# A change to a kernel

A Trainium2 kernel in raw Bass. Each change is traced through the code before it is run; then its result is given, and at the end why.

## The inputs

The reference program's inputs, by name, type and shape:

~~~text
x: float32 [32, 128, 256]
ctx_1024: float32 [32, 128, 256]
mask_BxSxS2_ff1: float32 [32, 128, 128]
L0_xattn_Wq: float32 [256, 256]
L0_xattn_bq: float32 [256]
L0_xattn_Wk: float32 [256, 256]
L0_xattn_bk: float32 [256]
L0_xattn_Wv: float32 [256, 256]
L0_xattn_bv: float32 [256]
L0_ffn_w1: float32 [1024, 256]
L0_ffn_b1: float32 [1024]
L0_ffn_w2: float32 [256, 1024]
L0_ffn_b2: float32 [256]
L1_xattn_Wq: float32 [256, 256]
L1_xattn_bq: float32 [256]
L1_xattn_Wk: float32 [256, 256]
L1_xattn_bk: float32 [256]
L1_xattn_Wv: float32 [256, 256]
L1_xattn_bv: float32 [256]
L1_xattn_Wo: float32 [256, 256]
L1_xattn_bo: float32 [256]
L1_ffn_router_w: float32 [8, 256]
L1_ffn_router_b: float32 [8]
L1_ffn_experts_inter: float32 [8, 256, 1024]
L1_ffn_experts_out: float32 [8, 1024, 256]
~~~

## The kernel

This version passes the check below. Parts that the changes do not touch are left out, as marked.

~~~python
from contextlib import ExitStack
import concourse.bass as bass
from concourse import mybir
F32 = mybir.dt.float32
F32R = mybir.dt.float32r
BF16 = mybir.dt.bfloat16
I32 = mybir.dt.int32
ALU = mybir.AluOpType
ACT = mybir.ActivationFunctionType
AX = mybir.AxisListType
P = 128
D = 256
KC = D // P
NH = 16
HD = D // NH
NI = 1024
IC = NI // P
NE = 8
B = 32
GB = 4
NG = B // GB
GT = GB * P
UH = 8
NU = GB * NH // UH
NT = 6
SR = NT * HD
EPS = 1e-5
MASKED = 10000.0
# ... lines 29 to 34 stand in the diff
WQ, WK, WV, WO = (0, 3), (1, 4), (2, 5), 6
def build(nc, x, ctxT, mask, wT, bq, bk, bv, bo, w1, w1T, b1, w2T, b2, rwT, rb, e1, e2, out):
# ... lines 37 to 44 left out
    with ctx:
        def sb(name, shape, dt=F32):
            return ctx.enter_context(nc.sbuf_tensor(name, shape, dt))
        def sem(name):
            return ctx.enter_context(nc.semaphore(name))
        w_hi = sb("w_hi", [P, 7, KC, D], F32R)
        w_lo = sb("w_lo", [P, 7, KC, D], F32R)
# ... lines 52 to 57 left out
        bv_sb = sb("bv_sb", [P, 2, D])
# ... lines 59 to 67 left out
        ones = sb("ones", [P, P])
        half = sb("half", [P, GB])
# ... lines 70 to 75 stand in the diff
        stats = sb("stats", [P, GB, 6])
        mv = sb("mv", [P, GB, 2])
# ... lines 78 to 81 left out
        xm_hi = sb("xm_hi", [P, KC, GT], F32R)
        xm_lo = sb("xm_lo", [P, KC, GT], F32R)
        c_raw = sb("c_raw", [P, KC, GT])
        c_hi = sb("c_hi", [P, KC, GT], F32R)
        c_lo = sb("c_lo", [P, KC, GT], F32R)
        pf = sb("pf", [P, KC, GT])
        parts = sb("parts", [P, 3, KC, GT], BF16)
        v_sb = sb("v_sb", [P, 2, GB, NH, HD + 1])
# ... lines 90 to 105 left out
        h_hi = sb("h_hi", [P, 3, GT], F32R)
        h_lo = sb("h_lo", [P, 3, GT], F32R)
        ew_raw = sb("ew_raw", [P, RING, 2 * D])
        ew_hi = sb("ew_hi", [P, RING, 2 * D], F32R)
        ew_lo = sb("ew_lo", [P, RING, 2 * D], F32R)
# ... lines 111 to 119 left out
        ps = ctx.enter_context(nc.psum_tensor("ps", [P, 8, 512], F32))
# ... lines 121 to 123 left out
        s_wload = [sem("s_wload_a"), sem("s_wload_b")]
# ... lines 125 to 127 left out
        s_whi = sem("s_weights_hi")
# ... lines 129 to 136 left out
        s_chi = sem("s_ctx_hi")
        s_clo = sem("s_ctx_lo")
        s_kvmm = sem("s_kv_products")
        s_vev = sem("s_v_evacuated")
        s_qmm = sem("s_q_products")
        s_pev = sem("s_projection_evacuated")
        s_ph = sem("s_part0")
# ... lines 144 to 146 left out
        s_scr = sem("s_parts_in_dram")
# ... lines 148 to 163 left out
        s_exp = sem("s_exp")
        s_pv = sem("s_pv")
# ... lines 166 to 184 left out
        s_fy = sem("s_ffn_scaled")
# ... lines 186 to 191 left out
        s_x3 = sem("s_x3")
# ... lines 193 to 199 left out
        s_ewhi = sem("s_expert_chunk_hi")
        s_ewlo = sem("s_expert_chunk_lo")
        s_m1 = sem("s_moe_up")
        s_mhhi = sem("s_moe_h_hi")
        s_mhlo = sem("s_moe_h_lo")
        s_m2 = sem("s_moe_down")
# ... lines 206 to 231 left out
        def count(value):
            return max(value, 0) if isinstance(value, int) else value
        def ln_index(stage, g):
            if stage == 3:
# ... lines 236 to 245 stand in the diff
            return 4 * g + 3 if isinstance(g, int) and g == NG - 1 else 4 * g + 4
        def ln_stats(dve, src, t):
# ... lines 248 to 276 left out
        def ln_scalar(act, t, hi):
            for c in range(KC):
                act.wait_ge(s_xtmm, KC * t + c + 1)
                act.activation(hi[:, c, :], ps[:, 6 + c, :], ACT.Copy).then_inc(s_xhi, 1)
        def split_products(pe, dst, l_hi, l_lo, r_hi, r_lo, n):
            terms = [(l, r) for c in range(n) for l, r in ((l_hi, r_hi), (l_hi, r_lo), (l_lo, r_hi))
                     for l, r in ((l(c), r(c)),)]
            for k, (l, r) in enumerate(terms):
                mm = pe.matmul(dst, l, r, start=(k == 0), stop=(k == len(terms) - 1))
            return mm
# ... lines 287 to 311 stand in the diff
            act.activation(c_hi[:], c_raw[:], ACT.Copy).then_inc(s_chi, 1)
# ... lines 313 to 326 stand in the diff
            for n in range(KC):
# ... lines 328 to 331 left out
                act.activation(pf[:, n, :], ps[:, n, :], ACT.Identity,
                               bias=bq_sb[:, l, n:n + 1], scale=QK_SCALE).then_inc(s_pev, 1)
        def q_tensor(pe, l, g, t):
            for c in range(KC):
                pe.wait_ge(s_xhi, KC * t + c + 1)
                for n in range(KC):
                    for w in (w_hi, w_lo):
                        pe.matmul(ps[:, n, :], w[:, WQ[l], c, n * P:(n + 1) * P], xT_hi[:, c, :],
                                  start=(c == 0 and w is w_hi), stop=False)
            pe.wait_ge(s_xlo, KC * t + KC)
            for n in range(KC):
                for c in range(KC):
# ... lines 344 to 353 stand in the diff
        def rest_pool(pool, p):
            pool.wait_ge(s_ph, p + 1)
            pool.tensor_tensor(pf[:], pf[:], parts[:, 0], ALU.subtract).then_inc(s_pr, 1)
        def part2_pool(pool, p):
            pool.wait_ge(s_pm, p + 1)
            pool.tensor_tensor(parts[:, 2], pf[:], parts[:, 1], ALU.subtract).then_inc(s_pl, 1)
        def v_vector(dve, l, g, batches):
            v = 2 * g + l
            for b in batches:
                dve.wait_ge(s_kvmm, 6 * v + KC + b + 1)
# ... lines 364 to 370 stand in the diff
            sp.wait_ge(s_pl, p + 1)
            sp.dma_start(scr.rearrange("t (c p) n -> p t c n", p=P), parts[:, :, :, :]).then_inc(s_scr, 16)
        def stack_load(sp, dst, scr, part_of, s, p, v, halves=(0, 1)):
            for hf_ in halves:
                if hf_ == 0:
                    sp.wait_ge(s_scr, 16 * (p + 1))
                cols = slice(hf_ * GT // 2, (hf_ + 1) * GT // 2)
                sp.wait_ge(s_stmm, count(NU * (v - 1) + NU // 2 * (hf_ + 1)))
                for j, part in enumerate(part_of):
                    sp.dma_start(dst[j * HD:(j + 1) * HD, :, cols],
                                 scr[part].rearrange("(h d) n -> d h n", d=HD)[:, :, cols]).then_inc(s[hf_], 16)
        def max_scores(pe, v, b, u, masked):
# ... lines 383 to 386 left out
            rows = slice(b * P, (b + 1) * P)
# ... lines 388 to 429 left out
        def transposed_out(pe, v, b):
            pe.wait_ge(s_pvc, GB * v + b + 1)
            pe.wait_ge(s_mtc, GB * v + min(b + 1 + AHEAD // 2, GB))
            pe.wait_ge(s_att, GB * v + b)
            for n in range(4):
                mm = pe.transpose(ps[:, 7, n * P:(n + 1) * P], pvs[:, b % 2, n * P:(n + 1) * P], ident[:])
            mm.then_inc(s_otmm, 1)
        def attention_products(pe, l, g, masked):
# ... lines 438 to 440 left out
            def scores_for_max(n):
                max_scores(pe, v, n // 2, n % 2, masked)
            def transposed_max(b):
                pe.wait_ge(s_mpk, GB * v + b + 1)
                pe.wait_ge(s_mtc, GB * v + b)
                if b == 0 and l == 0:
                    pe.wait_ge(s_wolo, KC * g)
                if b > AHEAD // 2:
                    pe.wait_ge(s_att, GB * v + b - AHEAD // 2)
                pe.transpose(ps_bf[0:2 * NH, 0:P], mpack[:, b % 2, :], identb[:]).then_inc(s_mtmm, 1)
            def shifted_scores(n):
                b, u = divmod(n, 2)
                j = NU * v + n
# ... lines 454 to 462 stand in the diff
                for k in range(UH):
# ... lines 464 to 471 left out
            def product_with_values(n):
                b, u = divmod(n, 2)
                pe.wait_ge(s_exp, NU * v + n + 1)
                if u == 0:
                    pe.wait_ge(s_pvc, GB * v + b)
                for k in range(UH):
                    h = UH * u + k
                    q = 32 * (h % 4)
# ... lines 480 to 490 stand in the diff
                    scores_for_max(n + AHEAD)
                if n + 1 < NU:
# ... lines 493 to 498 left out
        def attention_vector(dve, l, g, column=None):
            v = 2 * g + l
            def row_max(n):
                b, u = divmod(n, 2)
                for a in range(2):
                    dve.wait_ge(s_smm, 2 * (NU * v + n) + a + 1)
                    dve.tensor_reduce(mneg[:, b % 2, u * UH + 4 * a:u * UH + 4 * (a + 1)],
                                      ps[:, a, :].rearrange("p (h k) -> p h k", k=P),
                                      AX.X, ALU.max, negate=True).then_inc(s_max, 1)
                if u == 1:
                    dve.wait_ge(s_max, 2 * (NU * v + n + 1))
                    dve.wait_ge(s_mtmm, count(GB * v + b - 1))
                    dve.tensor_copy(mpack[:, b % 2, 0:NH], mneg[:, b % 2]).then_inc(s_mhi, 1)
                    dve.wait_ge(s_mhi, GB * v + b + 1)
                    dve.tensor_tensor(mpack[:, b % 2, NH:2 * NH], mneg[:, b % 2],
                                      mpack[:, b % 2, 0:NH], ALU.subtract).then_inc(s_mpk, 1)
            def normalise(b):
                dve.wait_ge(s_otmm, GB * v + b + 1)
                o = ps[:, 7, :].rearrange("p (h d) -> p h d", d=32)
                dve.reciprocal(rsum[:, b % 2, :], o[:, :, HD]).then_inc(s_rs, 1)
# ... lines 519 to 523 left out
                        dve.wait_ge(s_x1, GB * (g + 1))
# ... lines 525 to 534 stand in the diff
                if n % 2 == 0 and n > 0:
                    normalise(n // 2 - 1)
            normalise(GB - 1)
        def attention_scalar(act, l, g):
            v = 2 * g + l
            def max_copy(b):
                act.wait_ge(s_mtmm, GB * v + b + 1)
                act.wait_ge(s_mrow[b % 2], 32 * (2 * v + b // 2))
                act.activation(mrow[:, b % 2, :], ps_bf[0:2 * NH, 0:P], ACT.Copy).then_inc(s_mtc, 1)
            def exponential(n):
                j = NU * v + n
                act.wait_ge(s_stmm, j + 1)
                act.wait_ge(s_pv, count(j - 1))
                u = n % 2
                act.activation(prob[:, u, :], ps[:, 2 + 2 * u:4 + 2 * u, :], ACT.Exp).then_inc(s_exp, 1)
            def out_copy(b):
# ... lines 551 to 562 stand in the diff
                        max_copy((n + AHEAD) // 2)
        def attention_sync(sp, l, g):
            v = 2 * g + l
            for b in range(GB):
                sp.wait_ge(s_mtc, GB * v + b + 1)
# ... lines 568 to 576 stand in the diff
            dve.wait_ge(s_mask, 16 * (g + 1))
            dve.wait_ge(s_mflmm, g)
            dve.tensor_scalar(mdiff[:], mask_raw[:], 1.0, 0.0, ALU.not_equal, ALU.add,
                              accum_out=mcnt[:]).then_inc(s_mcnt, 1)
# ... lines 581 to 601 left out
        def ffn_tensor(pe, g, t):
# ... lines 603 to 607 left out
            def up(i):
                pe.wait_ge(s_gelu, IC * g + i - 1)
                up_part(i, xT_hi)
                up_part(i, xT_lo).then_inc(s_f1, 1)
            def down(i):
                for m, s in ((h_hi, s_fhi), (h_lo, s_flo)):
                    pe.wait_ge(s, IC * g + i + 1)
                    for b in range(GB):
                        mm = pe.matmul(ps[:, 2 + b // 2, (b % 2) * D:(b % 2 + 1) * D],
                                       m[:, i % 3, b * P:(b + 1) * P], sign2[:, i, :],
                                       start=(i == 0 and m is h_hi and b % 2 == 0),
                                       stop=(i == IC - 1 and m is h_lo), skip_group_check=True)
                mm.then_inc(s_f2, 1)
# ... lines 621 to 630 left out
        def ffn_scalar(act, g):
            for i in range(IC):
                act.wait_ge(s_f1, IC * g + i + 1)
                act.wait_ge(s_flo, count(IC * g + i - 1))
                if i == 0:
# ... lines 636 to 645 stand in the diff
                dve.wait_ge(s_fhi, n + 1)
                dve.tensor_tensor(h_lo[:, i % 3, :], hf[:, i % 2, :], h_hi[:, i % 3, :].bitcast(F32),
                                  ALU.subtract).then_inc(s_flo, 1)
# ... lines 649 to 651 left out
            for n in range(2):
                dve.tensor_tensor(y[:, 2 * n:2 * n + 2, :], ps[:, 2 + n, :].rearrange("p (b d) -> p b d", d=D),
                                  alpha2[:].unsqueeze(1).broadcast_to([P, 2, D]), ALU.mult).then_inc(s_fy, 1)
            for n in range(2):
                dve.wait_ge(s_fy, 2 * g + n + 1)
# ... lines 657 to 702 left out
        def router_tensor(pe, t):
            pe.wait_ge(s_xhi, KC * t + KC)
            pe.wait_ge(s_xlo, KC * t + KC)
            for b in range(GB):
                rows = slice(b * P, (b + 1) * P)
# ... lines 708 to 743 left out
        def expert_sync(sp, e, chunks):
            for i in chunks:
                n = IC * e + i
                r = i % RING
                if i >= RING:
                    sp.wait_ge(s_ewlo, n - RING + 1)
                sp.dma_start(ew_raw[:, r, 0:D].rearrange("p (c n) -> p c n", n=P), e1_c[e, i]).then_inc(s_ew[r], 16)
                sp.dma_start(ew_raw[:, r, D:2 * D], e2_c[e, i]).then_inc(s_ew[r], 16)
        def expert_split_scalar(act, e, i):
            n = IC * e + i
            r = i % RING
            act.wait_ge(s_ew[r], 32 * (2 * e + i // RING + 1))
            if i >= RING:
                act.wait_ge(s_m2, n - RING + 1)
            act.activation(ew_hi[:, r, :], ew_raw[:, r, :], ACT.Copy).then_inc(s_ewhi, 1)
        def expert_pool(pool, e, chunks):
            for i in chunks:
# ... lines 761 to 812 stand in the diff
                dve.scalar_tensor_tensor(out=acc[:, b], in0=ps[:, 4 + b // 2, (b % 2) * D:(b % 2 + 1) * D],
                                         scalar=column(b), in1=acc[:, b], op0=ALU.mult,
                                         op1=ALU.add).then_inc(s_macc, 1)
# ... lines 816 to 953 left out
        def _(sp):
# ... lines 955 to 959 left out
            for n in range(3):
                sp.dma_start(prob[:].rearrange("p u n -> p (u n)")[:, n * 2 * D:(n + 1) * 2 * D]
                             .rearrange("p (c d) -> p c d", d=D),
                             wT[4 + n].rearrange("(c p) d -> p c d", p=P)).then_inc(s_wload[1], 16)
            sp.dma_start(mask_raw[:], mask_g[0]).then_inc(s_mask, 16)
            sp.wait_ge(s_wlo, 1)
            sp.dma_start(ew_raw[:].rearrange("p r (a n) -> p (r a n)", a=1).rearrange("p (c n) -> p c n", c=KC),
                         w1T.rearrange("(c p) n -> p c n", p=P)).then_inc(s_wload[0], 16)
# ... lines 968 to 976 stand in the diff
                scratch_store(sp, q_scr[l], query_split(l, g))
            def load_k(l, g, halves=(0, 1)):
                stack_load(sp, ks, k_scr[l], K_PART, s_ks, key_split(l, g), 2 * g + l, halves)
            def load_q(l, g, halves=(0, 1)):
# ... lines 981 to 1007 stand in the diff
                        load_k(0, g + 1, (hf_,))
# ... lines 1009 to 1014 stand in the diff
            with sp.Fori(1, NG - 1) as g:
                body(g, False)
            body(NG - 1, True)
            expert_sync(sp, NG - 1, range(IC))
            general(sp, general_sync)
            sp.wait_ge(s_macc, GB * NE)
            sp.dma_start(out_g[0], acc[:]).then_inc(s_first, 16)
            sp.wait_ge(s_first, 16)
            sp.wait_ge(s_out, 16 * NG)
        @block.gpsimd
        def _(pool):
# ... lines 1026 to 1052 left out
            part2_pool(pool, 1)
            mask_pool(pool, 0)
            def store(g):
# ... lines 1056 to 1070 stand in the diff
                    part2_pool(pool, key_split(0, g + 1))
                bo_pool(pool, g, ln_index(2, g))
                if not last:
                    ln_pool(pool, ln_index(0, g + 1))
                rest_pool(pool, query_split(1, g))
                part2_pool(pool, query_split(1, g))
# ... lines 1077 to 1084 stand in the diff
            pool.wait_ge(s_x3, 2)
            pool.dma_start(acc[:], xr[:]).then_inc(s_out, 16)
            ln_pool(pool, ln_index(3, 0))
# ... lines 1088 to 1095 left out
        def _(act):
            act.wait_ge(s_small, SMALL)
            act.wait_ge(s_wload[0], 64)
            raw_a = ew_raw[:].rearrange("p r (c d) -> p r c d", d=D)
            raw_b = prob[:].rearrange("p u n -> p (u n)")
            act.activation(w_hi[:, 0:4], raw_a, ACT.Copy).then_inc(s_whi, 1)
            ctx_scalar(act, 0)
# ... lines 1103 to 1139 stand in the diff
            ln_scalar(act, ln_index(3, 0), xm_hi)
            router_scalar(act)
            with act.Fori(1, NG - 1) as g:
# ... lines 1143 to 1150 stand in the diff
            dve.memset(ps[:, 6, :], 0.0).then_inc(s_zero, 1)
            dve.memset(ks[SR:SR + 2, :, :], 1.0).then_inc(s_zero, 1)
# ... lines 1153 to 1156 left out
            dve.wait_ge(s_whi, 1)
            dve.tensor_tensor(w_lo[:, 0:4], raw_a, w_hi[:, 0:4].bitcast(F32), ALU.subtract).then_inc(s_wlo, 1)
            dve.wait_ge(s_whi, 2)
            dve.tensor_tensor(w_lo[:, 4:7].rearrange("p a c d -> p (a c d)"), raw_b[:, 0:6 * D],
                              w_hi[:, 4:7].rearrange("p a c d -> p (a c d)").bitcast(F32),
# ... lines 1162 to 1173 stand in the diff
            dve.tensor_reduce(alpha1[:], raw_b.rearrange("p (i d) -> p i d", d=D), AX.X, ALU.add,
                              apply_absolute_value=True).then_inc(s_alpha, 1)
            dve.wait_ge(s_alpha, 1)
            dve.tensor_scalar(alpha1[:], alpha1[:], 1.0 / D, None, ALU.mult).then_inc(s_alpha, 1)
            dve.wait_ge(s_whi, 5)
            dve.tensor_tensor(rw_lo[:], rw_raw[:], rw_hi[:].bitcast(F32), ALU.subtract).then_inc(s_wlo, 1)
            dve.wait_ge(s_a2mm, 1)
            dve.tensor_scalar(alpha2[:], ps[:, 5, 0:D], 1.0 / NI, None, ALU.mult).then_inc(s_alpha, 1)
# ... lines 1182 to 1207 stand in the diff
                    ln = ln_index(0, g + 1)
# ... lines 1209 to 1225 stand in the diff
                wo_vector(dve, g)
            body(0, False, None)
            dve.wait_ge(s_x3, 2)
# ... lines 1229 to 1232 left out
            dve.wait_ge(s_route, 1)
            dve.wait_ge(s_out, 16)
# ... lines 1235 to 1241 stand in the diff
        def _(pe):
            pe.wait_ge(s_const, CONSTS)
# ... lines 1244 to 1248 left out
            pe.wait_ge(s_vev, GB)
# ... lines 1250 to 1257 left out
            pe.wait_ge(s_pev, 2 * KC)
            pe.wait_ge(s_xlo, KC)
# ... lines 1260 to 1270 stand in the diff
                    kv_tensor(pe, 0, g + 1)
                ln_tensor(pe, ln_index(2, g))
                if not last:
                    pe.wait_ge(s_vev, GB * (2 * g + 3))
                q_tensor(pe, 1, g, ln_index(2, g))
                if not last:
# ... lines 1277 to 1288 stand in the diff
                if not last:
# ... lines 1290 to 1295 left out
            pe.wait_ge(s_max, 2 * NU * 2)
            router_tensor(pe, ln_index(3, 0))
            router_count_tensor(pe)
            pe.wait_ge(s_carry, 1)
# ... lines 1300 to 1307 stand in the diff
CONSTS = 9
# ... lines 1309 to 1342 left out
~~~

## The check

Each version is built for the chip and then run in the instruction-level simulator with its race detector on. The run must end, and the outputs must be finite and agree with the reference within bounds. A version can fail by a data race, a semaphore race, a deadlock, NaN or inf, wrong values, a read of memory that it has not written, or a refusal by the build. The simulator fills memory that was never written with NaN and refuses most reads of bytes that still belong to an earlier tile.

## Change 1, to the kernel above

~~~diff
--- before.py
+++ after.py
@@ -29,6 +29,7 @@
 CAPACITY = B * P // NE
 RING = 4
 AHEAD = 6
+EARLY = 3
 QK_SCALE = float(HD) ** -0.5
 Q_PART = (0, 0, 1, 1, 0, 2)
 K_PART = (0, 1, 0, 1, 2, 0)
@@ -70,6 +71,7 @@
         eps = sb("eps", [P, GB])
         far = sb("far", [P, GB])
         carrier = sb("carrier", [P, 1])
+        warm = sb("warm", [P, 1])
         xa = sb("xa", [P, GB, D])
         xr = sb("xr", [P, GB, D])
         xn = sb("xn", [P, GB, D])
@@ -236,10 +238,15 @@
                 return 4
             late = 1 if not isinstance(g, int) or g > 1 or (g == 1 and stage > 0) else 0
             return 3 * g + stage + late
+        def g_is_later(g):
+            return not isinstance(g, int) or g > 0
         def key_split(l, g):
             if l == 1:
                 return 4 * g + 2
             return 0 if isinstance(g, int) and g == 0 else 4 * g - 1
+        def last_query_split(g):
+            last = isinstance(g, int) and g == NG - 1
+            return query_split(1, g) if last else query_split(0, g + 1)
         def query_split(l, g):
             if l == 0:
                 return 4 * g + 1
@@ -287,25 +294,28 @@
         def kv_tensor(pe, l, g):
             v = 2 * g + l
             p = key_split(l, g)
-            pe.wait_ge(s_chi, g + 1)
-            pe.wait_ge(s_clo, g + 1)
             for n in range(KC):
-                cols = slice(n * P, (n + 1) * P)
-                split_products(pe, ps[:, n, :],
-                               lambda c: w_hi[:, WK[l], c, cols], lambda c: w_lo[:, WK[l], c, cols],
-                               lambda c: c_hi[:, c, :], lambda c: c_lo[:, c, :], KC).then_inc(s_kvmm, 1)
-                if l == 1 and n == 0:
-                    transposed_out(pe, 2 * g, GB - 1)
+                key_products(pe, l, g, n, n)
             for b in range(GB):
-                rows = slice(b * P, (b + 1) * P)
                 if b < 2:
                     pe.wait_ge(s_pev, KC * p + b + 1)
                 else:
                     pe.wait_ge(s_vev, GB * v + b - 1)
-                split_products(pe, ps[:, b % 2, 0:D],
-                               lambda c: c_hi[:, c, rows], lambda c: c_lo[:, c, rows],
-                               lambda c: w_hi[:, WV[l], c, :], lambda c: w_lo[:, WV[l], c, :],
-                               KC).then_inc(s_kvmm, 1)
+                value_products(pe, l, g, b, ps[:, b % 2, 0:D])
+        def key_products(pe, l, g, n, bank):
+            pe.wait_ge(s_clo, g + 1)
+            cols = slice(n * P, (n + 1) * P)
+            split_products(pe, ps[:, bank, :],
+                           lambda c: w_hi[:, WK[l], c, cols], lambda c: w_lo[:, WK[l], c, cols],
+                           lambda c: c_hi[:, c, :], lambda c: c_lo[:, c, :], KC).then_inc(s_kvmm, 1)
+        def value_products(pe, l, g, b, dst):
+            rows = slice(b * P, (b + 1) * P)
+            split_products(pe, dst,
+                           lambda c: c_hi[:, c, rows], lambda c: c_lo[:, c, rows],
+                           lambda c: w_hi[:, WV[l], c, :], lambda c: w_lo[:, WV[l], c, :],
+                           KC).then_inc(s_kvmm, 1)
+        def value_place(l, b):
+            return ps[:, b % 2, 0:D] if l == 0 else ps[:, 4 + b // 2, (b % 2) * D:(b % 2 + 1) * D]
         def ctx_scalar(act, g):
             act.wait_ge(s_ctx, 16 * (g + 1))
             act.wait_ge(s_kvmm, 6 * 2 * g)
@@ -313,14 +323,15 @@
         def ctx_pool(pool, g):
             pool.wait_ge(s_chi, g + 1)
             pool.tensor_tensor(c_lo[:], c_raw[:], c_hi[:].bitcast(F32), ALU.subtract).then_inc(s_clo, 1)
-        def k_scalar(act, l, g):
+        def k_scalar(act, l, g, chunks=range(KC)):
             p = key_split(l, g)
+            first_bank = 0 if l == 0 else 2
             if l == 0:
                 act.wait_ge(s_flo, count(IC * g))
-            for n in range(KC):
+            for n in chunks:
                 act.wait_ge(s_kvmm, 6 * (2 * g + l) + n + 1)
                 act.wait_ge(s_pl, p)
-                act.activation(pf[:, n, :], ps[:, n, :], ACT.Identity,
+                act.activation(pf[:, n, :], ps[:, first_bank + n, :], ACT.Identity,
                                bias=bk_sb[:, l, n:n + 1]).then_inc(s_pev, 1)
         def q_scalar(act, l, g):
             p = query_split(l, g)
@@ -344,10 +355,10 @@
                     mm = pe.matmul(ps[:, n, :], w_hi[:, WQ[l], c, n * P:(n + 1) * P], xT_lo[:, c, :],
                                    start=False, stop=(c == KC - 1))
                 mm.then_inc(s_qmm, 1)
-        def part0_vector(dve, p):
-            dve.wait_ge(s_pev, KC * (p + 1))
-            dve.wait_ge(s_scr, 16 * p)
-            dve.tensor_copy(parts[:, 0], pf[:]).then_inc(s_ph, 1)
+        def part0_scalar(act, p):
+            act.wait_ge(s_pev, KC * (p + 1))
+            act.wait_ge(s_scr, 16 * p)
+            act.activation(parts[:, 0], pf[:], ACT.Copy).then_inc(s_ph, 1)
         def part1_vector(dve, p):
             dve.wait_ge(s_pr, p + 1)
             dve.tensor_copy(parts[:, 1], pf[:]).then_inc(s_pm, 1)
@@ -364,7 +375,7 @@
                 if b == 0:
                     dve.wait_ge(s_pv, count(NU * (v - 1)))
                 dve.tensor_tensor(v_sb[:, l, b, :, 0:HD],
-                                  ps[:, b % 2, 0:D].rearrange("p (h d) -> p h d", d=HD),
+                                  value_place(l, b).rearrange("p (h d) -> p h d", d=HD),
                                   bv_sb[:, l, :].rearrange("p (h d) -> p h d", d=HD),
                                   ALU.add).then_inc(s_vev, 1)
         def scratch_store(sp, scr, p):
@@ -454,9 +465,13 @@
                 pe.wait_ge(s_mrow[b % 2], 32 * (2 * v + b // 2 + 1))
                 pe.wait_ge(s_exp, count(j - 1))
                 if n == 0 and l == 0:
-                    pe.wait_ge(s_x3, 2 * g)
+                    pe.wait_ge(s_pev, KC * (key_split(1, g) + 1))
+                elif n == 1 and l == 0:
+                    pe.wait_ge(s_vev, GB * (v + 2))
+                elif n == 0 and g_is_later(g):
+                    pe.wait_ge(s_mhlo, IC * g)
                 elif n == 0:
-                    pe.wait_ge(s_fy, 2 * (g + 1))
+                    pe.wait_ge(s_fy, 2)
                 elif n == 1 and l == 1:
                     pe.wait_ge(s_macc, GB * g)
                 rows = slice(b * P, (b + 1) * P)
@@ -480,11 +495,50 @@
                     mm = pe.matmul(ps[q:q + HD + 1, 6, (h // 4) * P:(h // 4 + 1) * P],
                                    v_sb[:, l, b, h, :], prob[:, u, k * P:(k + 1) * P], start=True, stop=True)
                 mm.then_inc(s_pv, 1)
-            for n in range(AHEAD):
-                scores_for_max(n)
-                if n % 2 == 0 and n > 0:
-                    transposed_max(n // 2 - 1)
-            transposed_max(AHEAD // 2 - 1)
+            if l == 0:
+                scores_for_max(0)
+                scores_for_max(1)
+                pe.wait_ge(s_x3, 2 * g)
+                key_products(pe, 1, g, 0, 2)
+                scores_for_max(2)
+                transposed_max(0)
+                key_products(pe, 1, g, 1, 3)
+                scores_for_max(3)
+                scores_for_max(4)
+                transposed_max(1)
+                value_products(pe, 1, g, 0, value_place(1, 0))
+                value_products(pe, 1, g, 1, value_place(1, 1))
+                scores_for_max(5)
+                value_products(pe, 1, g, 2, value_place(1, 2))
+                value_products(pe, 1, g, 3, value_place(1, 3))
+                transposed_max(2)
+            else:
+                if g_is_later(g):
+                    pe.wait_ge(s_fy, 2 * (g + 1))
+                    expert_up(pe, g - 1, 3)
+                    expert_up(pe, g - 1, 4)
+                    expert_up(pe, g - 1, 5)
+                    expert_down(pe, g - 1, 3)
+                pe.wait_ge(s_pev, KC * (last_query_split(g) + 1))
+                scores_for_max(0)
+                if g_is_later(g):
+                    expert_up(pe, g - 1, 6)
+                    expert_down(pe, g - 1, 4)
+                scores_for_max(1)
+                if g_is_later(g):
+                    expert_up(pe, g - 1, 7)
+                    expert_down(pe, g - 1, 5)
+                scores_for_max(2)
+                transposed_max(0)
+                if g_is_later(g):
+                    expert_down(pe, g - 1, 6)
+                scores_for_max(3)
+                if g_is_later(g):
+                    expert_down(pe, g - 1, 7)
+                scores_for_max(4)
+                transposed_max(1)
+                scores_for_max(5)
+                transposed_max(2)
             shifted_scores(0)
             for n in range(NU):
                 if n + AHEAD < NU:
@@ -525,10 +579,25 @@
                 dve.tensor_tensor(att[:, b].rearrange("p (h d) -> p h d", d=HD), o[:, :, 0:HD],
                                   rsum[:, b % 2, :].unsqueeze(2).broadcast_to([P, NH, HD]),
                                   ALU.mult).then_inc(s_att, 1)
-            for n in range(AHEAD):
-                row_max(n)
-                if n == 3 and column is not None:
-                    expert_add(dve, g - 1, column)
+            if l == 0:
+                for n in range(AHEAD):
+                    row_max(n)
+                v_vector(dve, 1, g, range(GB))
+                part1_vector(dve, key_split(1, g))
+            else:
+                later = g_is_later(g)
+                if later:
+                    expert_low(dve, g - 1, 5)
+                row_max(0)
+                if later:
+                    expert_low(dve, g - 1, 6)
+                row_max(1)
+                if later:
+                    expert_low(dve, g - 1, 7)
+                for n in range(2, AHEAD):
+                    row_max(n)
+                    if n == 3 and later:
+                        expert_add(dve, g - 1, column)
             for n in range(NU):
                 if n + AHEAD < NU:
                     row_max(n + AHEAD)
@@ -551,12 +620,22 @@
                 act.wait_ge(s_pv, NU * v + 2 * b + 2)
                 act.wait_ge(s_otmm, count(GB * v + b - 1))
                 act.activation(pvs[:, b % 2, :], ps[:, 6, :], ACT.Copy).then_inc(s_pvc, 1)
-            for b in range(AHEAD // 2):
-                max_copy(b)
+            if l == 0:
+                k_scalar(act, 1, g, range(0, 1))
+                max_copy(0)
+                k_scalar(act, 1, g, range(1, 2))
+                part0_scalar(act, key_split(1, g))
+                max_copy(1)
+                max_copy(2)
+            else:
+                for b in range(AHEAD // 2):
+                    max_copy(b)
             exponential(0)
             for n in range(NU):
                 if n + 1 < NU:
                     exponential(n + 1)
+                if l == 0 and g_is_later(g) and 0 <= n - 3 < EARLY:
+                    expert_split_scalar(act, g - 1, n - 3)
                 if n % 2:
                     out_copy(n // 2)
                     if n + AHEAD < NU:
@@ -568,9 +647,13 @@
                 for k in range(2):
                     sp.dma_start(qs[SR + k:SR + k + 1, :, b * P:(b + 1) * P],
                                  mrow[k * NH:(k + 1) * NH, b % 2, :]).then_inc(s_mrow[b % 2], 16)
+                if l == 0 and b == AHEAD // 2 - 1 and g_is_later(g):
+                    expert_sync(sp, g - 1, range(RING))
         def x1_pool(pool, g):
             pool.wait_ge(s_out, 16 * g)
             for b in range(GB):
+                if g_is_later(g) and b < EARLY:
+                    expert_pool(pool, g - 1, range(b, b + 1))
                 pool.wait_ge(s_att, GB * 2 * g + b + 1)
                 pool.tensor_tensor(xr[:, b], xa[:, b], att[:, b], ALU.add).then_inc(s_x1, 1)
         def mask_vector(dve, g):
@@ -636,10 +719,14 @@
                     act.wait_ge(s_pl, 4 * g + 3)
                 act.activation(hf[:, i % 2, :], ps[:, i % 2, :], ACT.Gelu,
                                bias=b1_sb[:, i:i + 1], scale=alpha1[:, i:i + 1]).then_inc(s_gelu, 1)
+                if g_is_later(g) and 1 <= i <= 4:
+                    expert_split_scalar(act, g - 1, EARLY + i - 1)
         def ffn_vector(dve, g):
             for i in range(IC):
                 n = IC * g + i
                 dve.wait_ge(s_gelu, n + 1)
+                if g_is_later(g) and i < EARLY:
+                    dve.wait_ge(s_m2, n - IC + 1)
                 if i >= 3:
                     dve.wait_ge(s_f2, n - 2)
                 dve.tensor_copy(h_hi[:, i % 3, :], hf[:, i % 2, :]).then_inc(s_fhi, 1)
@@ -761,52 +848,42 @@
                 pool.wait_ge(s_ewhi, IC * e + i + 1)
                 pool.tensor_tensor(ew_lo[:, i % RING, :], ew_raw[:, i % RING, :],
                                    ew_hi[:, i % RING, :].bitcast(F32), ALU.subtract).then_inc(s_ewlo, 1)
-        def expert_tensor(pe, e):
-            def up(i):
-                n = IC * e + i
-                r = i % RING
-                if i >= 2:
-                    pe.wait_ge(s_mhlo, n - 1)
-                pe.wait_ge(s_ewhi, n + 1)
-                pe.wait_ge(s_ewlo, n + 1)
-                split_products(pe, ps[:, i % 2, :],
-                               lambda c: ew_hi[:, r, c * P:(c + 1) * P], lambda c: ew_lo[:, r, c * P:(c + 1) * P],
-                               lambda c: xm_hi[:, c, :], lambda c: xm_lo[:, c, :], KC).then_inc(s_m1, 1)
-            def down(i):
-                n = IC * e + i
-                r = i % RING
-                pe.wait_ge(s_mhhi, n + 1)
-                for k, (m, w) in enumerate(((h_hi, ew_hi), (h_hi, ew_lo), (h_lo, ew_hi))):
-                    if k == 2:
-                        pe.wait_ge(s_mhlo, n + 1)
-                    for b in range(GB):
-                        mm = pe.matmul(ps[:, 4 + b // 2, (b % 2) * D:(b % 2 + 1) * D],
-                                       m[:, i % 3, b * P:(b + 1) * P], w[:, r, D:2 * D],
-                                       start=(i == 0 and k == 0 and b % 2 == 0),
-                                       stop=(i == IC - 1 and k == 2), skip_group_check=True)
-                mm.then_inc(s_m2, 1)
-            up(0)
-            up(1)
-            for i in range(IC):
-                if i + 2 < IC:
-                    up(i + 2)
-                down(i)
-        def expert_scalar(act, e):
-            for i in range(IC):
-                n = IC * e + i
-                act.wait_ge(s_m1, n + 1)
-                if i >= 3:
-                    act.wait_ge(s_m2, n - 2)
-                act.activation(h_hi[:, i % 3, :], ps[:, i % 2, :], ACT.Relu).then_inc(s_mhhi, 1)
-                if i >= 1 and i - 1 + RING < IC:
-                    expert_split_scalar(act, e, i - 1 + RING)
-        def expert_vector(dve, e):
-            for i in range(IC):
-                n = IC * e + i
-                dve.wait_ge(s_mhhi, n + 1)
-                dve.scalar_tensor_tensor(out=h_lo[:, i % 3, :], in0=ps[:, i % 2, :], scalar=0.0,
-                                         in1=h_hi[:, i % 3, :].bitcast(F32), op0=ALU.max,
-                                         op1=ALU.subtract).then_inc(s_mhlo, 1)
+        def hidden_bank(i):
+            return i % 2 + (0 if i < EARLY else 2)
+        def expert_up(pe, e, i):
+            n = IC * e + i
+            r = i % RING
+            if i >= 2:
+                pe.wait_ge(s_mhlo, n - 1)
+            pe.wait_ge(s_ewhi, n + 1)
+            pe.wait_ge(s_ewlo, n + 1)
+            split_products(pe, ps[:, hidden_bank(i), :],
+                           lambda c: ew_hi[:, r, c * P:(c + 1) * P], lambda c: ew_lo[:, r, c * P:(c + 1) * P],
+                           lambda c: xm_hi[:, c, :], lambda c: xm_lo[:, c, :], KC).then_inc(s_m1, 1)
+        def expert_down(pe, e, i):
+            n = IC * e + i
+            r = i % RING
+            pe.wait_ge(s_mhhi, n + 1)
+            for k, (m, w) in enumerate(((h_hi, ew_hi), (h_hi, ew_lo), (h_lo, ew_hi))):
+                if k == 2:
+                    pe.wait_ge(s_mhlo, n + 1)
+                for b in range(GB):
+                    mm = pe.matmul(ps[:, 4 + b // 2, (b % 2) * D:(b % 2 + 1) * D],
+                                   m[:, i % 3, b * P:(b + 1) * P], w[:, r, D:2 * D],
+                                   start=(i == 0 and k == 0 and b % 2 == 0),
+                                   stop=(i == IC - 1 and k == 2), skip_group_check=True)
+            mm.then_inc(s_m2, 1)
+        def expert_relu(act, e, i):
+            n = IC * e + i
+            act.wait_ge(s_m1, n + 1)
+            if i >= 3:
+                act.wait_ge(s_m2, n - 2)
+            act.activation(h_hi[:, i % 3, :], ps[:, hidden_bank(i), :], ACT.Relu).then_inc(s_mhhi, 1)
+        def expert_low(dve, e, i):
+            dve.wait_ge(s_mhhi, IC * e + i + 1)
+            dve.scalar_tensor_tensor(out=h_lo[:, i % 3, :], in0=ps[:, hidden_bank(i), :], scalar=0.0,
+                                     in1=h_hi[:, i % 3, :].bitcast(F32), op0=ALU.max,
+                                     op1=ALU.subtract).then_inc(s_mhlo, 1)
         def expert_add(dve, e, column):
             dve.wait_ge(s_m2, IC * (e + 1))
             for b in range(GB):
@@ -968,9 +1045,6 @@
             sp.wait_ge(s_wlo, 2)
             sp.dma_start(prob[:].rearrange("p u n -> p (u n)").rearrange("p (i d) -> p i d", d=D),
                          w1.rearrange("(i p) d -> p i d", p=P)).then_inc(s_wload[1], 16)
-            sp.wait_ge(s_whi, 3)
-            sp.dma_start(ew_raw[:].rearrange("p r n -> p (r n)").rearrange("p (i d) -> p i d", d=D),
-                         w2T.rearrange("(i p) d -> p i d", p=P)).then_inc(s_wload[0], 16)
             def store_k(l, g):
                 scratch_store(sp, k_scr[l], key_split(l, g))
             def store_q(l, g):
@@ -981,27 +1055,24 @@
                 stack_load(sp, qs, q_scr[l], Q_PART, s_qs, query_split(l, g), 2 * g + l, halves)
             def body(g, last):
                 attention_sync(sp, 0, g)
+                store_k(1, g)
+                load_k(1, g)
                 if not last:
                     sp.wait_ge(s_clo, g + 1)
                     sp.dma_start(c_raw[:], ctx_g[g + 1]).then_inc(s_ctx, 16)
-                if not isinstance(g, int) or g > 0:
-                    expert_sync(sp, g - 1, range(RING))
-                if not last:
                     sp.wait_ge(s_x1, GB * (g + 1))
                     sp.dma_start(xa[:], x_g[g + 1]).then_inc(s_x, 16)
                     sp.wait_ge(s_mcnt, g + 1)
                     sp.wait_ge(s_mparts, g + 1)
                     sp.dma_start(mask_raw[:], mask_g[g + 1]).then_inc(s_mask, 16)
-                store_k(1, g)
-                load_k(1, g)
+                if g_is_later(g):
+                    expert_sync(sp, g - 1, range(RING, IC))
                 if not last:
                     store_k(0, g + 1)
                 store_q(1, g)
                 load_q(1, g)
                 if not last:
                     store_q(0, g + 1)
-                if not isinstance(g, int) or g > 0:
-                    expert_sync(sp, g - 1, range(RING, IC))
                 attention_sync(sp, 1, g)
                 if not last:
                     for hf_ in range(2):
@@ -1009,6 +1080,9 @@
                         load_q(0, g + 1, (hf_,))
             store_k(0, 0)
             load_k(0, 0)
+            sp.wait_ge(s_whi, 3)
+            sp.dma_start(ew_raw[:].rearrange("p r n -> p (r n)").rearrange("p (i d) -> p i d", d=D),
+                         w2T.rearrange("(i p) d -> p i d", p=P)).then_inc(s_wload[0], 16)
             store_q(0, 0)
             load_q(0, 0)
             body(0, False)
@@ -1056,15 +1130,15 @@
                 pool.wait_ge(s_x3, 2 * (g + 1))
                 pool.dma_start(out_g[g], xr[:]).then_inc(s_out, 16)
             def body(g, last):
+                rest_pool(pool, key_split(1, g))
+                part2_pool(pool, key_split(1, g))
                 x1_pool(pool, g)
                 ln_pool(pool, ln_index(1, g))
-                rest_pool(pool, key_split(1, g))
-                part2_pool(pool, key_split(1, g))
                 b2_pool(pool, g, ln_index(1, g))
                 if not last:
                     ctx_pool(pool, g + 1)
-                if not isinstance(g, int) or g > 0:
-                    expert_pool(pool, g - 1, range(RING))
+                if g_is_later(g):
+                    expert_pool(pool, g - 1, range(EARLY, IC - 1))
                 ln_pool(pool, ln_index(2, g))
                 if not last:
                     rest_pool(pool, key_split(0, g + 1))
@@ -1077,8 +1151,8 @@
                 if not last:
                     rest_pool(pool, query_split(0, g + 1))
                     part2_pool(pool, query_split(0, g + 1))
-                if not isinstance(g, int) or g > 0:
-                    expert_pool(pool, g - 1, range(RING, IC))
+                if g_is_later(g):
+                    expert_pool(pool, g - 1, range(IC - 1, IC))
                 if not last:
                     mask_pool(pool, g + 1)
             body(0, False)
@@ -1103,37 +1177,52 @@
             act.wait_ge(s_wload[1], 48)
             act.activation(w_hi[:, 4:7].rearrange("p a c d -> p (a c d)"), raw_b[:, 0:6 * D], ACT.Copy).then_inc(s_whi, 1)
             k_scalar(act, 0, 0)
+            part0_scalar(act, 0)
             ln_scalar(act, 0, xT_hi)
             q_scalar(act, 0, 0)
             act.wait_ge(s_wload[0], 80)
             act.activation(sign1[:].rearrange("p c n -> p (c n)"), ew_raw[:].rearrange("p r n -> p (r n)"),
                            ACT.Sign).then_inc(s_whi, 1)
+            part0_scalar(act, 1)
             act.wait_ge(s_wload[0], 96)
             act.activation(sign2[:].rearrange("p i d -> p (i d)"), ew_raw[:].rearrange("p r n -> p (r n)"),
                            ACT.Sign).then_inc(s_whi, 1)
             act.activation(rw_hi[:], rw_raw[:], ACT.Copy).then_inc(s_whi, 1)
             act.wait_ge(s_alpha, 1)
             act.activation(raw_b, ew_raw[:].rearrange("p r n -> p (r n)"), ACT.Abs).then_inc(s_abs, 1)
+            def table(function):
+                act.activation(warm[:], half[:, 0:1], function)
             def body(g, last):
                 attention_scalar(act, 0, g)
-                k_scalar(act, 1, g)
-                if not isinstance(g, int) or g > 0:
-                    for i in range(RING):
-                        expert_split_scalar(act, g - 1, i)
+                table(ACT.Gelu)
+                if g_is_later(g):
+                    for i in range(EARLY):
+                        expert_relu(act, g - 1, i)
                 ln_scalar(act, ln_index(1, g), xT_hi)
                 if not last:
                     ctx_scalar(act, g + 1)
                 ffn_scalar(act, g)
+                table(ACT.Exp)
                 if not last:
                     k_scalar(act, 0, g + 1)
+                    part0_scalar(act, key_split(0, g + 1))
                 ln_scalar(act, ln_index(2, g), xT_hi)
                 q_scalar(act, 1, g)
+                part0_scalar(act, query_split(1, g))
                 if not last:
                     ln_scalar(act, ln_index(0, g + 1), xT_hi)
                     q_scalar(act, 0, g + 1)
-                if not isinstance(g, int) or g > 0:
+                if g_is_later(g):
                     act.wait_ge(s_f2, IC * (g + 1))
-                    expert_scalar(act, g - 1)
+                    expert_relu(act, g - 1, 3)
+                    expert_relu(act, g - 1, 4)
+                if not last:
+                    part0_scalar(act, query_split(0, g + 1))
+                if g_is_later(g):
+                    expert_relu(act, g - 1, 5)
+                    expert_split_scalar(act, g - 1, IC - 1)
+                    expert_relu(act, g - 1, 6)
+                    expert_relu(act, g - 1, 7)
                 attention_scalar(act, 1, g)
                 wo_scalar(act, g)
             body(0, False)
@@ -1143,8 +1232,11 @@
                 body(g, False)
             body(NG - 1, True)
             for i in range(RING):
-                expert_split_scalar(act, NG - 1, i)
-            expert_scalar(act, NG - 1)
+                expert_split_scalar(act, NE - 1, i)
+            for i in range(IC):
+                expert_relu(act, NE - 1, i)
+                if 1 <= i <= RING:
+                    expert_split_scalar(act, NE - 1, RING + i - 1)
             general(act, general_scalar)
         @block.vector
         def _(dve):
@@ -1162,12 +1254,10 @@
                               ALU.subtract).then_inc(s_wlo, 1)
             dve.wait_ge(s_x, 16)
             ln_stats(dve, xa, 0)
-            part0_vector(dve, 0)
             part1_vector(dve, 0)
             v_vector(dve, 0, 0, range(GB))
             ln_norm(dve, xa, 0)
             ln_low(dve, 0, xT_hi, xT_lo)
-            part0_vector(dve, 1)
             part1_vector(dve, 1)
             mask_vector(dve, 0)
             dve.wait_ge(s_wload[1], 64)
@@ -1182,26 +1272,25 @@
             mask_flag_vector(dve, 0)
             def body(g, last, column):
                 attention_vector(dve, 0, g)
-                ln, p = ln_index(1, g), key_split(1, g)
+                ln = ln_index(1, g)
+                if g_is_later(g):
+                    expert_low(dve, g - 1, 0)
                 dve.wait_ge(s_x1, GB * (g + 1))
                 ln_stats(dve, xr, ln)
-                part0_vector(dve, p)
-                v_vector(dve, 1, g, range(0, 2))
+                if g_is_later(g):
+                    expert_low(dve, g - 1, 1)
+                    expert_low(dve, g - 1, 2)
                 ln_norm(dve, xr, ln)
-                part1_vector(dve, p)
-                v_vector(dve, 1, g, range(2, GB))
                 ln_low(dve, ln, xT_hi, xT_lo)
                 ffn_vector(dve, g)
                 ln = ln_index(2, g)
                 dve.wait_ge(s_x2, 2 * (g + 1))
                 ln_stats(dve, xr, ln)
                 if not last:
-                    p = key_split(0, g + 1)
-                    part0_vector(dve, p)
                     v_vector(dve, 0, g + 1, range(0, 2))
                 ln_norm(dve, xr, ln)
                 if not last:
-                    part1_vector(dve, p)
+                    part1_vector(dve, key_split(0, g + 1))
                     v_vector(dve, 0, g + 1, range(2, GB))
                 ln_low(dve, ln, xT_hi, xT_lo)
                 if not last:
@@ -1209,17 +1298,15 @@
                     dve.wait_ge(s_x, 16 * (g + 2))
                     ln_stats(dve, xa, ln)
                     ln_norm(dve, xa, ln)
-                p = query_split(1, g)
-                part0_vector(dve, p)
-                part1_vector(dve, p)
+                    mask_vector(dve, g + 1)
+                part1_vector(dve, query_split(1, g))
                 if not last:
                     ln_low(dve, ln, xT_hi, xT_lo)
-                    p = query_split(0, g + 1)
-                    part0_vector(dve, p)
-                    part1_vector(dve, p)
-                    mask_vector(dve, g + 1)
-                if column is not None:
-                    expert_vector(dve, g - 1)
+                if g_is_later(g):
+                    expert_low(dve, g - 1, 3)
+                    expert_low(dve, g - 1, 4)
+                if not last:
+                    part1_vector(dve, query_split(0, g + 1))
                 attention_vector(dve, 1, g, column)
                 if not last:
                     mask_flag_vector(dve, g + 1)
@@ -1235,7 +1322,8 @@
             with dve.Fori(1, NG - 1) as g:
                 body(g, False, lambda b: route[:, b, bass.ds(g - 1, 1)])
             body(NG - 1, True, lambda b: route[:, b, NG - 2:NG - 1])
-            expert_vector(dve, NG - 1)
+            for i in range(IC):
+                expert_low(dve, NE - 1, i)
             expert_add(dve, NG - 1, lambda b: route[:, b, NG - 1:NG])
             general(dve, general_vector)
         @block.tensor
@@ -1260,11 +1348,19 @@
             def body(g, last):
                 attention_tensor(pe, 0, g)
                 pe.wait_ge(s_max, 2 * NU * (2 * g + 1))
-                kv_tensor(pe, 1, g)
+                pe.wait_ge(s_exp, NU * (2 * g + 1))
+                if g_is_later(g):
+                    expert_up(pe, g - 1, 0)
+                transposed_out(pe, 2 * g, GB - 1)
+                if g_is_later(g):
+                    expert_up(pe, g - 1, 1)
+                    expert_up(pe, g - 1, 2)
+                    for i in range(EARLY):
+                        expert_down(pe, g - 1, i)
                 pe.wait_ge(s_att, GB * (2 * g + 1))
                 ln_tensor(pe, ln_index(1, g))
-                pe.wait_ge(s_vev, GB * (2 * g + 2))
-                pe.wait_ge(s_exp, NU * (2 * g + 1))
+                if g_is_later(g):
+                    pe.wait_ge(s_mhlo, IC * g - IC + EARLY)
                 ffn_tensor(pe, g, ln_index(1, g))
                 pe.wait_ge(s_gelu, IC * (g + 1))
                 if not last:
@@ -1277,12 +1373,6 @@
                     ln_tensor(pe, ln_index(0, g + 1))
                     pe.wait_ge(s_pev, KC * (query_split(1, g) + 1))
                     q_tensor(pe, 0, g + 1, ln_index(0, g + 1))
-                    pe.wait_ge(s_pev, KC * (query_split(0, g + 1) + 1))
-                else:
-                    pe.wait_ge(s_pev, KC * (query_split(1, g) + 1))
-                if not isinstance(g, int) or g > 0:
-                    expert_tensor(pe, g - 1)
-                    pe.wait_ge(s_mhlo, IC * g)
                 attention_tensor(pe, 1, g)
                 transposed_out(pe, 2 * g + 1, GB - 1)
                 pe.wait_ge(s_exp, NU * (2 * g + 2))
@@ -1300,8 +1390,13 @@
             with pe.Fori(1, NG - 1) as g:
                 body(g, False)
             body(NG - 1, True)
-            expert_tensor(pe, NG - 1)
             pe.wait_ge(s_x3, 2 * NG)
+            expert_up(pe, NE - 1, 0)
+            expert_up(pe, NE - 1, 1)
+            for i in range(IC):
+                if i + 2 < IC:
+                    expert_up(pe, NE - 1, i + 2)
+                expert_down(pe, NE - 1, i)
             pe.wait_ge(s_macc, GB * NE)
             general(pe, general_tensor)
 SMALL = 16 * 9
~~~

### Trace

1. Hunks in order.
- `EARLY = 3`; new `warm [P,1]`; helpers `g_is_later`, `last_query_split`.
- `kv_tensor` is split into `key_products` and `value_products`, the `s_chi` wait is dropped, and `value_place(1,b)` is banks 4/5.
- `k_scalar` for l=1 reads banks 2,3. `part0` moves from DVE to ACT. `v_vector` reads `value_place`.
- `shifted_scores` gets new waits on `s_pev`, `s_vev`, `s_mhlo`, and its `s_fy` wait is changed.
- PE attention prologue: l=0 holds layer-1 keys (banks 2,3) and values (4,5); l=1 holds expert up 3..7 and down 3..7.
- DVE, ACT, SP and Pool attention code receive the matching pieces.
- `ffn_scalar` runs splits 3..6; `ffn_vector` waits on `s_m2`.
- Expert functions become per chunk; `hidden_bank` is 0,1,0,3,2,3,2,3.
- The w2T load is moved. All five bodies are reordered, `table()` is added, and the tails are rewritten.

2. The dropped `s_chi` wait. `ctx_pool` waits `s_chi >= g+1` before incrementing `s_clo`, so `s_clo >= g+1` covers `c_hi`.

3. Banks 2..5 in the l=0 prologue. The keys follow `pe.wait_ge(s_x3, 2 * g)`. The body of group g-1 holds `pe.wait_ge(s_exp, NU * (2 * g + 2))`, which covers the exp reads. Keys increment `s_kvmm` to 6v+1 and 6v+2, values to 6v+3..6v+6; this is the old numbering. `shifted_scores(0)` (banks 2,3) waits `s_pev >= KC*(4g+3)`, and n=1 (banks 4,5) waits `s_vev >= GB*(2g+2)`, all four layer-1 evacuations.

4. Two values share a bank. `v_vector` b=0 waits `6v+3` only, so can DVE read bank 4 while PE writes b=1 there?
- `v_vector` comes after `row_max(5)`, which waits `s_smm` of `scores_for_max(5)`, issued after values 0 and 1. The Trainium skill, "PSUM — Partial Sum Buffer", states that matmuls complete in program order, so bank 4 is closed.
- Bank 5: b=2 waits 6v+5 and reads columns 0:256, while value 3 writes columns 256:512 and is met only at 6v+6. The same page states that disjoint columns of one bank and quadrant still collide. No printed wait orders the pair.
- DVE must first run two max reductions of 512 columns plus b=0 and b=1. PE needs only twelve matmuls of 256 columns, so an actual overlap in time is unlikely. The gap is structural and remains a possible fault.

5. The part0 chain for p=4g+2. ACT runs `k_scalar` n=0, which waits `s_pl >= p`, produced in the previous body (for g=0, before the bodies). `part0_scalar` waits `s_scr >= 16p`, which SP stores earlier. Pool `rest_pool` now opens the body, DVE `part1_vector` follows `v_vector`, and Pool `part2_pool` follows that. None of these waits on a later attention step, so there is no cycle.

6. Expert loads, g=1, e=0.
- `expert_sync` for chunks 0..3 has no wait when i<RING. It follows `s_mtc` for b=2 on SP.
- The earlier readers of `ew_raw` are the splits and `expert_pool` of e-1. PE waited `s_ewlo` for chunk 7 in `expert_up(7)` of the previous group, ahead of `transposed_max`, so the chain holds.
- Split i<RING writes `ew_hi` without an `s_m2` wait. It follows exponentials that depend on PE work after `expert_down(7)` of e-1.
- Split 3 waits `s_ew[3] >= 32*(2e+1)`, loaded. Splits 4,5,6 wait `s_m2 >= 1,2,3`, and downs 0..2 precede the FFN.
- The chunk 7 load waits `s_ewlo >= 4`. Pool issues chunk 3 after `ctx_pool`, once ACT's FFN step i=1 has run. No cycle is found.

7. Early experts. `expert_up(0)` into bank 0 follows `s_max` and `s_exp`. `up(2)` waits `s_mhlo >= 1`; DVE's `expert_low(0)` comes before its `s_x1` wait. The downs wait `s_mhlo` 2 and 3, which come after `ln_stats`. That needs `s_x1`, hence `s_att`, hence `transposed_out`, issued earlier. `ln_stats` is left out.

8. `h_hi` reuse by relu 0..2: the last readers are down 5..7 of e-1, ordered through the exp chain. In `ffn_vector`, the wait `s_m2 >= n-IC+1` for g=1, i=0 is 1, which is down(0) of e=0. `hf` use begins under `s_pl >= 4g+3`.

9. Accumulation in banks 4,5. `expert_down` starts at i=0 (after attention 0) and ends at i=7 (attention 1 prologue). Who writes banks 4,5 in between? FFN down uses banks 2,3; `kv_tensor` and `q_tensor` use 0,1; `ln_scalar` reads 6,7. `shifted_scores(1)` for l=1 waits `s_macc >= GB*g`. The printed lines leave the partial sums intact.

10. Late experts, g=1. `expert_up(3)` into bank 3 and `up(4)` into bank 2 follow `s_fy >= 4`, both FFN evacuations. `up(5)` waits `s_mhlo >= 4`, `low(3)`, which follows relu 3.
- ACT order: `q_scalar(0,g+1)`, relu 3, relu 4, part0, relu 5, split 7, relu 6, relu 7.
- Relu 4 waits `s_m2 >= 2`, met. Relu 6 waits `s_m2 >= 4`, and split 7 also waits 4; both are down(3).
- Down(3) waits `s_mhlo >= 4`. DVE reaches `low(3)` after `ln_low(0,g+1)`, with no later dependency.
- `up(6)` waits `s_ewlo >= 7` from Pool's `range(3,7)`.
- `up(7)` waits `s_ewlo >= 8`, which Pool issues after `part2_pool(query_split(0,2))`. That needs DVE `part1_vector`, which sits before attention on DVE.
- DVE: `low(5)`, `row_max(0)`, `low(6)`, `row_max(1)`, `low(7)`. PE issues up(6) after scores 0 and up(7) after scores 1. The waits inside `max_scores` are left out; scores 2 reusing banks after `row_max(1)` is satisfiable.
- `shifted_scores(0)` waits `s_mhlo >= 8g`, covering banks 2,3.

11. FFN `h` slots against relu 3. ACT waits `s_f2 >= IC*(g+1)` before relu 3, and `low(3)` inherits it through `s_mhhi`. The FFN's banks 0,1 are guarded by `s_mhlo >= IC*g-IC+3`.

12. The tail, e=7. `up(2)` into bank 0 waits low 0. `up(3)` and `up(4)` follow `s_x3 >= 16`. `up(5)` waits low 3. Splits 4..7 wait downs 0..3, and PE issues `up(i+2)` before `down(i)`, so `up(4)` needs down 0, already issued. This closes.

13. The w2T move. `sp.wait_ge(s_whi, 3)` needs ACT's sign1, which follows `q_scalar(0,0)`, whose dependencies (`store_k(0,0)` at most) are already issued. `part0_scalar(1)` needs `s_scr >= 16`, met. `s_wload[0]` reaches 80 before the w2T DMA is issued, so the counts stay unambiguous.

14. `table`. Each call writes `warm` on ACT with no increment and no wait, twice per body, and it reads `half`.
- The writer of `half` is left out; ACT has waited on many later stages by then.
- The repeated writes to `warm` complete without any semaphore. The Trainium skill, "PSUM — Partial Sum Buffer", calls the ScalarE queue strict FIFO. Later ACT instructions increment semaphores that are waited on before the next `table`, which orders the writes if completion follows that queue.
- Nothing reads `warm`.

15. Weighing. No deadlock, count error or wrong value follows from the printed lines. One pair has no ordering line: DVE's read of bank 5 (b=2, wait 6v+5) against PE's `value_products(..., 3, ...)` into the other half of the bank. It exists from g=0, and every group repeats it. The bytes are disjoint and the timing favours PE, so it is flagged only if the detector orders by bank. The unsignalled `warm` writes rank second. The forecast is a PSUM bank conflict on bank 5, with a pass as a close alternative.

Verdict before the run: it fails with a data race (chance of passing: 42 in 100).

### Result

The version failed with a data race.

~~~text
PsumBankConflict: PSUM bank conflict (core 0): DVE READ(ps) and the earlier PE WRITE(ps) both use PSUM bank 5, partitions 0-31, and nothing orders them: the earlier instruction is PE instruction #151 and engine DVE is only synchronized with PE instructions through #145.
Prior Instruction I-4129 :  PE Matmult out=[dt.float32@ps_set+2816:[[4096, 128], [1, 256]]] in=[dt.float32r@w_hi_set+2816:[[3584, 128], [1, 256]], dt.float32r@c_lo_set+896:[[1024, 128], [1, 128]]] start_tensor_calc=False stop_tensor_calc=True tile_size=(128, 128) tile_position=(0, 0)  update:S[s_kv_products]++1
Current Instruction I-2133 : DVE TensorTensor wait:S[s_kv_products]>=11 out=[dt.float32@v_sb_set+1632:[[2176, 128], [17, 16], [1, 16]]] in=[dt.float32@ps_set+2560:[[4096, 128], [1, 256]], dt.float32@bv_sb_set+256:[[512, 128], [1, 256]]] op=AluOpType.add  update:S[s_v_evacuated]++1
~~~

## Trying a fix

Step 4 found it: DVE I-2133 (`s_kv_products>=11`, group 0, b=2) reads bank 5 while PE #151 writes its upper half, known only through #145. For layer 1, `v_vector` must wait for both products of a bank: 10, then 12. Bank 4 gets it explicitly too.

~~~diff
--- before.py
+++ after.py
@@ -372,5 +372,5 @@
             v = 2 * g + l
             for b in batches:
-                dve.wait_ge(s_kvmm, 6 * v + KC + b + 1)
+                dve.wait_ge(s_kvmm, 6 * v + KC + (b if l == 0 else b | 1) + 1)
                 if b == 0:
                     dve.wait_ge(s_pv, count(NU * (v - 1)))
~~~

Each layer-1 read now waits for the second product of its bank, so the last write of the bank precedes it. PE issues value 3 without waiting for any of its group's layer-1 value evacuations, and its count of 12 was already awaited at b=3, so no cycle arises. What remains is a fault the first one hid: the moved expert steps, the unsignalled writes of `warm`, or a left-out wait. A pass is more likely than not. Chance of passing: 66 in 100.

The patched version passed the check.

The run confirms that waiting for a bank's second product removes the conflict; the patched version was not run on a chip. The patch cures the fault, and the moved expert steps and `table` pass with it. It gives up the overlap of the read at b=2 with value 3. At b=0 the count of 10 states an order that `row_max(5)` already gave. The printed lines show no further place to mend.

## Why change 1 failed

The deciding rule is in the Trainium skill, "PSUM — Partial Sum Buffer": two engines on one bank and quadrant collide even at disjoint columns, with an error status and wrong reads. A chip would be harmed whenever the two overlap; how often is not run. Before the change the per-batch wait sufficed because batches alternated banks, `ps[:, b % 2, 0:D]`, and PE waited on `s_vev` before reusing one.

The trace in hindsight. Step 4 decided it. The message settles step 15's doubt: the detector orders by bank. The patched version leaves `table` untouched and passes, so the `warm` writes are not flagged.

Step 6 is false in one point for its stated case g=1, e=0: there is no expert e-1 and group 0 issues no `expert_up(7)`, so the earlier readers of `ew_raw` are the weight reads before the loop (ACT's Copy, Sign and Abs, DVE's `w_lo`); its chain through e-1 holds only from g=2. Step 8 has the same slip: for g=1 the last readers of `h_hi` before relu 0..2 are the FFN down products of group 0, not down 5..7 of an expert e-1. Steps 7, 10, 13 and 14 rested on left-out lines (`ln_stats`, `max_scores`, the start of `q_scalar`, the writer of `half`); step 4's "overlap in time is unlikely" was a guess.

To carry over. When a change packs two matmul outputs into halves of one PSUM bank, check that each evacuation is ordered against every matmul into that bank on the same quadrants, not only the one whose columns it reads: for instance, its wait or an earlier one on its engine covers that matmul, or that matmul waits for the evacuation.
